# A change to a kernel

A Trainium2 kernel in raw Bass. Each change is traced through the code before it is run; then its result is given, and at the end why.

## The inputs

From the reference program:

~~~python
kernel_name = 'mk_decoder_preln_d2_seqx_r8_f8f5ca'
~~~

The reference program's inputs, by name, type and shape:

~~~text
x: float32 [8, 256, 256]
ctx_2048: float32 [8, 64, 256]
mask_BxS2_ff1: float32 [8, 64]
mask_BxS2_bk0: bool [8, 64]
L0_attn_w_qkv: float32 [256, 6144]
L0_attn_w_o: float32 [2048, 256]
L0_xattn_Wq: float32 [256, 256]
L0_xattn_bq: float32 [256]
L0_xattn_Wk: float32 [256, 256]
L0_xattn_bk: float32 [256]
L0_xattn_Wv: float32 [256, 256]
L0_xattn_bv: float32 [256]
L0_xattn_Wqf: float32 [64, 16]
L0_xattn_Wkf: float32 [64, 16]
L0_xattn_Wo: float32 [256, 256]
L0_xattn_bo: float32 [256]
L0_ffn_weight1: bfloat16 [704, 256]
L0_ffn_weight2: bfloat16 [704, 256]
L0_ffn_weight3: bfloat16 [256, 704]
L1_xattn_norm_w: float32 [256]
L1_xattn_wq: float32 [256, 256]
L1_xattn_wk: float32 [256, 256]
L1_xattn_wv: float32 [256, 256]
L1_xattn_wo: float32 [256, 256]
L1_xattn_wg: float32 [256, 256]
L1_ffn_c_fc: float32 [256, 1024]
L1_ffn_c_proj: float32 [256, 1024]
~~~

## The kernel

This version passes the check below. Parts that the changes do not touch are left out, as marked.

~~~python
from contextlib import ExitStack
import numpy as np
import concourse.bass as bass
from concourse import mybir
F32 = mybir.dt.float32
F16 = mybir.dt.float16
BF16 = mybir.dt.bfloat16
I32 = mybir.dt.int32
ALU = mybir.AluOpType
ACT = mybir.ActivationFunctionType
AX = mybir.AxisListType
RMAX = bass.bass_isa.ReduceOp.max
RADD = bass.bass_isa.ReduceOp.add
P = 128
B, S, D = 8, 256, 256
KT = D // P
ST = S // P
NT = B * ST
H, DH = 16, 128
M = 64
XH, XD = 16, 16
# ... lines 22 to 28 left out
SPLIT_TOP = 64.0
# ... lines 30 to 34 left out
STREAMS = 4
# ... lines 36 to 55 left out
def attention_part(nc, g, block):
    ctx = ExitStack()
    sb = lambda n, s, d=F32: ctx.enter_context(nc.sbuf_tensor(n, s, d))
    sem = g.sem
# ... lines 60 to 66 left out
    BLK = 64
# ... lines 68 to 70 left out
    QB = D // BLK
    FULL = FF // P
# ... lines 73 to 76 left out
    CHUNK = -(-BLOCKS // ROUNDS)
# ... lines 78 to 106 left out
    ctxt = sb("ctx_t", [P, KT, B * M])
# ... lines 108 to 111 left out
    bdk = sb("feature_k", [P, XH // KT * FD])
# ... lines 113 to 115 left out
    k0t = sb("k0_t", [P, KT, B * M])
    vaug = sb("v_aug", [P, NP, 2, XH, XD + 1])
    maski = sb("mask_words", [P, B * M], I32)
# ... lines 119 to 129 left out
    kv_parts = [[t[:, :, 0:XD] for t in kv_heads], [t[:, :, XD:XD + 1] for t in kv_heads]]
# ... lines 131 to 151 left out
    part = [sb("nf4_part0", [P, CHUNK * BLK], BF16), sb("nf4_part1", [P, CHUNK * BLK], BF16)]
# ... lines 153 to 155 left out
    bank = [g.PS[:, b, :] for b in range(8)]
    half2 = lambda ap: ap.rearrange("p (t n) -> p t n", t=2)
    qk_ps = bank[0:2]
    sc_ps = [half2(b) for b in bank[2:4]]
    sc_both = g.PS[:, 2:4, :].rearrange("p b (t n) -> p (b t) n", t=ST)
    xm_ps = [half2(b) for b in bank[4:6]]
    m_ps = bank[6]
# ... lines 163 to 168 stand in the diff
    mv_ready = sem("mv_ready")
    veps_ready = sem("veps_ready")
    rstd_ready = sem("rstd_ready")
    xn_ready = sem("xn_ready")
    xnt_full = sem("xnt_full")
    xnh_ready = sem("xnh_ready")
    xnl_ready = sem("xnl_ready")
# ... lines 176 to 182 left out
    whi_ready = sem("whi_ready")
    wlo_ready = sem("wlo_ready")
# ... lines 185 to 267 left out
    def _(sp):
# ... lines 269 to 312 left out
        def by_column(t, flat):
            places = []
            for n in range(2):
                at = n * FULL * QB
# ... lines 317 to 320 left out
            at = (2 * FULL + 1) * QB
            places.append((t[:, at:at + KT * R3].rearrange("p (k j) -> p k j", k=KT),
# ... lines 323 to 368 left out
    def _(pool):
# ... lines 370 to 387 left out
        def kept_bias(a):
            rows = slice(a * M, (a + 1) * M)
            own = vaug[rows, :, a, :, 0:XD]
            shape = [M, NP, XH, XD]
            nc.gpsimd.tensor_tensor(own, bv0[rows, :].rearrange("p (h e) -> p h e", e=XD).unsqueeze(1).broadcast_to(shape),
                                    keep0[rows, :].unsqueeze(2).unsqueeze(3).broadcast_to(shape),
                                    ALU.mult).then_inc(bias_kept, 1)
            pool.wait_ge(bias_kept, 2 * a + 1)
            nc.gpsimd.tensor_copy(vaug[rows, :, a, :, XD:XD + 1],
                                  keep0[rows, :].unsqueeze(2).unsqueeze(3).broadcast_to([M, NP, XH, 1])).then_inc(
# ... lines 398 to 400 left out
        nc.gpsimd.memset(g.v1[:, :, :, :, :], 0.0).then_inc(cleared, 1)
        pool.wait_ge(second_loads, 48)
        pool.wait_ge(cleared, 3)
        kept_bias(0)
        rstd_of(1)
        pool.wait_ge(rstd_ready, 2)
        kept_bias(1)
# ... lines 408 to 413 stand in the diff
        def step(i, c, h, nth, r):
            st, s1_ = Step(i, c), Step(i, c - 1)
            un = (st.u + 1) % 2
            for a in range(2):
                if preps(i, c, 2 + a):
                    pool.wait_ge(whi_ready, h * 2 + (3 + a))
                    weights_lo(un, a)
# ... lines 421 to 438 left out
    def _(act):
        def split_hi(u, h, a):
            for s in (2 * a, 2 * a + 1):
                last = nc.scalar.activation(wst[:, u, s, :], wst[:, u, s, :], ACT.Copy, scale=wsc[:, u, s:s + 1])
            last.then_inc(wscaled, 1)
            act.wait_ge(wscaled, h * 2 + (1 + a))
            nc.scalar.activation(whi[:, u, 2 * a:2 * a + 2], wst[:, u, 2 * a:2 * a + 2], ACT.Copy).then_inc(whi_ready, 1)
        def value_out_hi(u):
            nc.scalar.activation(mhi[:, u].rearrange("p k d -> p (k d)"), m_ps, ACT.Copy,
                                 scale=1.0 / SPLIT_TOP).then_inc(mhi_ready, 1)
        def token_half(t):
            act.wait_ge(xnt_full, t + 1)
            nc.scalar.activation(xnh[:, :, t * P:(t + 1) * P],
                                 qk_ps[t % 2][:, 0:KT * P].rearrange("p (k n) -> p k n", k=KT),
                                 ACT.Copy).then_inc(xnh_ready, 1)
# ... lines 454 to 465 left out
        for m in range(KT):
            act.wait_ge(k1_full, m + 1)
            nc.scalar.activation(g.k1t[:, m, :], bank[6 + m], ACT.Copy, scale=float(XD) ** -0.5).then_inc(k1_ready, 1)
        def key_values(q):
            act.wait_ge(kv_full, q + 1)
            for a in range(2):
                rows, cols = slice(a * FD, (a + 1) * FD), slice(a * (XD + 1), (a + 1) * (XD + 1))
                for b in range(2):
                    for e in range(2):
                        last = nc.scalar.activation(
                            g.kv0[rows, 2 * q + b, 4 * e:4 * e + 4, cols],
                            bank[4 + e][rows, 0:4 * 2 * 34].rearrange("p (j b c) -> p j b c", j=4, b=2)[:, :, b, cols],
                            ACT.Copy)
# ... lines 479 to 482 left out
        def score_rows(i, par):
            for s in range(2):
                act.wait_ge(qk_full, i * 2 + s + 1)
                nc.scalar.activation(qk[:, par, s, :], qk_ps[s], ACT.Copy).then_inc(qk_ready, 1)
        for t in range(NT - 2):
# ... lines 488 to 497 left out
            if t % 4 == 1:
                q = t // 4
                act.wait_ge(v1_full, q + 1)
                for a in range(2):
                    rows = slice(a * M, (a + 1) * M)
# ... lines 503 to 513 left out
        def step(i, c, h, nth, r):
# ... lines 515 to 528 left out
            if runs(i, 1):
# ... lines 530 to 533 left out
                nc.scalar.activation(nbias[:, :], nmax[:, :], ACT.Copy, bias=float(np.log(EXP_TOP)),
                                     scale=unscale[:, s1_.u, 0:1]).then_inc(nbias_ready, 1)
# ... lines 536 to 547 left out
            if known(i) and i == KV_HI:
                act.wait_ge(lin_step, 9)
                for n, (kv, hi, _) in enumerate(kv_parts):
                    nc.scalar.activation(hi, kv, ACT.Copy, scale=g.lin_scale[:, 1 + n:2 + n]).then_inc(kv_halves, 1)
            for n in range(2):
                if known(i) and i == ROUNDING[n]:
                    act.wait_ge(tern, 2)
                    nc.scalar.activation(tf[n], tf[n], ACT.Copy, bias=ROUND, scale=trec[:, n:n + 1]).then_inc(tround, 1)
# ... lines 556 to 565 left out
        def gated_weights(w):
            act.wait_ge(wt_full, w + 1)
            nc.scalar.activation(g.w12t[:, w // KT, w % KT, :], bank[w % 2].bitcast(BF16)[:, 0:FF],
                                 ACT.Copy).then_inc(wt_ready, 1)
# ... lines 570 to 579 left out
    def _(dve):
        def statistics(p):
            tiles = range(TP * p, TP * (p + 1))
            dve.wait_ge(x_loaded[p], 16)
            for t in tiles:
                nc.vector.bn_stats(stats[:, t, :], g.X[:, t, :]).then_inc(stats_ready, 1)
# ... lines 586 to 589 left out
            nc.vector.tensor_scalar(rstd[:, TP * p:TP * (p + 1)], mv[:, TP * p:TP * (p + 1), 1], LN_EPS, None,
                                    ALU.add).then_inc(veps_ready, 1)
# ... lines 592 to 594 left out
        def scales(u, h):
# ... lines 596 to 601 left out
            nc.vector.reciprocal(wsc[:, u, :], amall[:, u, :]).then_inc(recip_ready, 1)
# ... lines 603 to 615 left out
        def context_values(p):
# ... lines 617 to 619 left out
            for a in range(2):
                rows = slice(a * M, (a + 1) * M)
                own = vaug[rows, p, a, :, 0:XD]
                nc.vector.scalar_tensor_tensor(out=own, in0=bank[4 + p // 2][rows, p % 2 * D:(p % 2 + 1) * D]
                                               .rearrange("p (h e) -> p h e", e=XD), scalar=keep0[rows, p:p + 1], in1=own,
                                               op0=ALU.mult, op1=ALU.add).then_inc(vaug_ready, 1)
# ... lines 626 to 647 left out
        def block_sums():
            dve.wait_ge(s1_in, 16)
            nc.vector.tensor_reduce(srow[:, :], s1[:, :, :], AX.X, ALU.add).then_inc(nsum_ready, 1)
            nc.vector.tensor_reduce(smax[0:RB, :], s1[:, 0:2, :], AX.X, ALU.max).then_inc(nsum_ready, 1)
# ... lines 652 to 667 left out
        for t in range(NT):
# ... lines 669 to 679 left out
            if t == NT - 1:
                dve.wait_ge(cleared, 2)
                dve.wait_ge(block_max_ready, 3)
                nc.vector.reciprocal(divide[:, 0:BLOCKS], s1t[:, :]).then_inc(divide_ready, 1)
# ... lines 684 to 712 left out
        def level_part(r, k):
            cols = table[:, bass.ds(r * (CHUNK * BLK), CHUNK * BLK)]
            by_block = lambda ap: ap.rearrange("p (b w) -> p b w", w=BLK)
            scale = lambda t: t[:, bass.ds(r * CHUNK, CHUNK)].unsqueeze(2).broadcast_to([P, CHUNK, BLK])
# ... lines 717 to 719 left out
            if k == 0:
                nc.vector.tensor_tensor(by_block(cols), by_block(cols), scale(divide), ALU.mult).then_inc(lv, 1)
# ... lines 722 to 734 left out
            else:
# ... lines 736 to 740 left out
                nc.vector.tensor_tensor(pos[:, :], pos[:, :], neg[:, :], ALU.add).then_inc(lv, 1)
                done(3)
                nc.vector.tensor_tensor(by_block(cols), by_block(pos[:, :]), scale(repeat), ALU.mult).then_inc(lv, 1)
        def first_statistics(p):
            tiles = range(TP * p, TP * (p + 1))
            dve.wait_ge(x_added, STEPS - NP + p + 1)
            for t in tiles:
                nc.vector.bn_stats(stats[:, t, :], g.X[:, t, :]).then_inc(early_stats, 1)
# ... lines 749 to 752 left out
            nc.vector.tensor_scalar(rstd[:, TP * p:TP * (p + 1)], mv[:, TP * p:TP * (p + 1), 1], LN_EPS, None,
                                    ALU.add).then_inc(early_eps, 1)
# ... lines 755 to 760 left out
        def linear_scales():
# ... lines 762 to 768 left out
            nc.vector.scalar_tensor_tensor(out=top(0, 1), in0=top(0, 1), scalar=float(D), in1=top(2, 3), op0=ALU.mult,
                                           op1=ALU.add).then_inc(lin_step, 1)
# ... lines 771 to 774 left out
            nc.vector.reciprocal(lin_rec[:, :], top(2, 5)).then_inc(lin_step, 1)
# ... lines 776 to 783 left out
        def step(i, c, h, nth, r):
            st, s1_, s2 = Step(i, c), Step(i, c - 1), Step(i, c - 2)
            un = (st.u + 1) % 2
            if runs(i, 2):
                dve.wait_ge(exp_ready, i - 1)
                nc.vector.reciprocal(rrow[:, s2.par, :], rowsum[:, s2.par, :]).then_inc(rrh_ready, 1)
                with nc.allow_low_precision("the half that the other half corrects"):
                    nc.vector.reciprocal(rhl[:, s2.par, :, 0], rowsum[:, s2.par, :]).then_inc(rrh_ready, 1)
# ... lines 792 to 803 left out
            if runs(i, 1):
                dve.wait_ge(sc_full, i)
                nc.vector.tensor_reduce(nmax[:, :], sc_both, AX.X, ALU.max, negate=True).then_inc(nmax_ready, 1)
# ... lines 807 to 818 left out
            if runs(i, 2):
# ... lines 820 to 824 left out
                nc.vector.scalar_tensor_tensor(out=csum[:, :], in0=halves[:, :, 0], scalar=unscale[:, s2.u, 1:2],
                                               in1=csraw[:, :], op0=ALU.mult, op1=ALU.add).then_inc(csum_ready, 1)
# ... lines 827 to 871 left out
            if i == TERNARY:
                dve.wait_ge(tsum_in, 16)
                nc.vector.tensor_reduce(tall[:, :], trows[:, :, :].rearrange("p q s -> p s q"), AX.X,
                                        ALU.add).then_inc(tall_ready, 1)
# ... lines 876 to 879 left out
                nc.vector.reciprocal(trec[:, :], g.tscale[:, :]).then_inc(tern, 1)
                nc.vector.tensor_scalar(g.tscale255[:, :], g.tscale[:, 1:2], 1.0 / 255.0, None, ALU.mult)
                dve.wait_ge(mask_loaded, 16)
                nc.vector.tensor_copy(g.maskf[:, :, :], maski[:, :].rearrange("p (b m) -> p b m", m=M)).then_inc(mask_ready, 1)
                dve.wait_ge(mask_ready, 1)
                nc.vector.tensor_reduce(g.anykey[:, :], g.maskf[:, :, :], AX.X, ALU.max).then_inc(mask_ready, 1)
# ... lines 886 to 893 left out
                nc.vector.reciprocal(sprod[:, :], g.unhidden[:, :]).then_inc(hidden, 1)
# ... lines 895 to 899 left out
    def _(pe):
# ... lines 901 to 1005 left out
        def step(i, c, h, nth, r):
# ... lines 1007 to 1018 left out
            if runs(i, 2):
# ... lines 1020 to 1038 left out
                for b in range(2):
                    for t in range(ST):
                        at = (b * ST + t) * 2
# ... lines 1042 to 1068 left out
        def gated_weights(w):
# ... lines 1070 to 1075 left out
            for m in range(FULL):
                at = n * FULL * D + m * D + k * P
                nc.tensor.transpose(bank[w % 2].bitcast(BF16)[:, m * P:(m + 1) * P], table[:, at:at + P], g.identb[:, :])
# ... lines 1079 to 1082 left out
        for q in range(2):
            pe.wait_ge(wt_ready, 3 + q)
            for k in range(3 * q, 3 * q + 3):
                rows = min(P, FF - k * P)
                for n in range(KT):
                    at = k % 3 * D + n * P
                    src = table[:, W3 + n * FF + k * P:W3 + n * FF + k * P + rows]
                    last = nc.tensor.transpose(bank[q].bitcast(BF16)[0:rows, at:at + P], src, g.identb[:, :])
            last.then_inc(wt_full, 1)
    ctx.close()
def streams_part(nc, g, block):
    ctx = ExitStack()
    R = range(B)
    shared_by = lambda made: [made[b % STREAMS] for b in R]
    sb = lambda n, sh, d=F32: shared_by([ctx.enter_context(nc.sbuf_tensor(f"{n}_{s}", sh, d)) for s in range(STREAMS)])
    sem = g.sem
    HK = XH // KT
    xs = [g.X[:, ST * b:ST * (b + 1), :] for b in R]
    xn = sb("xn_stream", [P, ST, D])
    xt = sb("xt_stream", [P, KT, S])
    lin_xt = [g.first_xt[b] if b < STREAMS else xt[b] for b in R]
    ot = sb("ot_stream", [P, KT, S])
# ... lines 1105 to 1111 left out
    den = sb("den_stream", [P, ST, XH])
    shift = sb("shift_stream", [P, ST])
    small = sb("small_stream", [P, 16])
    PA = [g.PS[:, 2 * (b % STREAMS), :] for b in R]
    PB = [g.PS[:, 2 * (b % STREAMS) + 1, :] for b in R]
    both = [g.PS[:, 2 * (b % STREAMS):2 * (b % STREAMS) + 2, :] for b in R]
    tiles = lambda ap: ap.rearrange("p (t n) -> p t n", t=2)
    row_tiles = [slice(P // 2 * r, P // 2 * (r + 1)) for r in range(2)]
    xh = [xt[s][:, 0, :].bitcast(F16).rearrange("p (k n) -> p k n", k=KT) for s in R]
    xl = [xt[s][:, 1, :].bitcast(F16).rearrange("p (k n) -> p k n", k=KT) for s in R]
# ... lines 1122 to 1126 left out
    hl = lambda s, m: flat16(ot[s])[:, m] if m < 4 else flat16(qt[s])[:, m - 4]
# ... lines 1128 to 1131 left out
    pt = [mid[s][:, :] for s in R]
# ... lines 1133 to 1146 left out
    lin_o_full, lin_den, lin_rden, lin_o = (sem(f"lin_{k}") for k in ("o_full", "den", "rden", "o"))
    lin_ot_full, lin_ot, lin_out = (sem(f"lin_{k}") for k in ("ot_full", "ot", "out"))
    ffn_hi = sem("ffn_xt_hi")
    ffn_ab, ffn_tanh, ffn_u, ffn_h, ffn_hh, ffn_hl = (
        stream_sems(f"ffn_{k}") for k in ("ab", "tanh", "u", "h", "h_hi", "h_lo"))
    ffn_out = sem("ffn_out")
    fat_e_full, fat_max, fat_exp, fat_rsum, fat_p = (sem(f"fat_{k}") for k in ("e_full", "max", "exp", "rsum", "p"))
# ... lines 1154 to 1161 stand in the diff
    twot = lambda k: [sem(f"ter_{k}{t}") for t in range(ST)]
    ter_h_full, ter_relu, ter_sq, ter_max, ter_scale = (twot(k) for k in ("h_full", "relu", "sq", "max", "scale"))
    ter_n, ter_nt_full, ter_nt, ter_out = (twot(k) for k in ("n", "nt_full", "nt", "out"))
    ter_first_added = sem("ter_first_added")
    stored = sem("stored")
    NORM = ["stats", "aggr", "eps", "sh", "xn", "lo"]
    ROWS_BY_SCALAR = ("mem", "ter")
    row_shift = {k: sem(f"{k}_row_shift") for k in ROWS_BY_SCALAR}
    def norm_work(layer, after, more):
        return [f"{layer}_stats DVE .66 {after}", f"{layer}_aggr DVE .16", f"{layer}_eps DVE .08", f"{layer}_pow POOL .67",
                *([f"{layer}_sh DVE .12", f"{layer}_xn ACT .98"] if layer in ROWS_BY_SCALAR else [f"{layer}_xn DVE .65"]),
                f"{layer}_turn PE .47"] + [f"{layer}_{w}" for w in more]
    work = norm_work("lin", "", ["bias POOL 1.25 lin_xn", "xt ACT .49 lin_turn"])
    work += ["lin_q PE 1.83", "lin_qt ACT .74", "lin_f0 PE 1.0", "lin_h0 ACT .5 lin_f0", "lin_h1 ACT .5",
             "lin_l0 DVE .61 lin_h0", "lin_l1 DVE .61 lin_h1", "lin_f1 PE 1.0", "lin_h2 ACT .5", "lin_h3 ACT .5",
             "lin_l2 DVE .61 lin_h2", "lin_l3 DVE .61 lin_h3", "lin_o PE 1.5", "lin_den DVE .17", "lin_rden DVE .27",
             "lin_on DVE .75", "lin_ot PE .47", "lin_ote ACT .49", "lin_out PE 1.83", "lin_add DVE .6 lin_out lin_bias"]
    work += norm_work("ffn", "lin_add", ["xt ACT .49", "lo DVE .6"])
    for place in range(2 * FFT + 3):
        for back, part in enumerate(("ab PE .87", "tanh ACT .29", "u DVE .33", "h DVE .39", "hi ACT .32", "lo POOL .64")):
# ... lines 1182 to 1186 left out
                work += [f"ffn_{name}{m} {length} {after}"]
    work += [f"ffn_out PE 3.03 ffn_lo{FFT - 1}", "ffn_add DVE .67"]
    work += norm_work("fat", "ffn_add", ["xt ACT .49", "e PE 1.74 fat_xn"])
    work += ["fat_max DVE .61", "fat_exp ACT .9", "fat_rsum DVE .08", "fat_p DVE .52", "fat_pt PE .45 fat_p fat_xt",
             "fat_pte ACT .49", "fat_out PE 1.83", "fat_add DVE .6"]
    work += norm_work("mem", "fat_add", ["xt ACT .74"])
# ... lines 1193 to 1200 stand in the diff
        work += [f"ter{t}_{w}" for w in ("h PE 1.74" + (" ter0_nte ter0_add" if t else ""), "max DVE 1.13", "m0 DVE .12",
                                         f"relu ACT 1.0 ter{t}_max", f"c0 DVE .24 ter{t}_m0", "c1 DVE .08",
                                         f"sq ACT 1.04 ter{t}_relu ter{t}_c1", "n DVE .6", "nt PE .45", "nte ACT .91",
                                         "out PE .9", "add DVE .4")]
    turns = turns_by_engine(work)
    def in_turns(eng, stage):
# ... lines 1207 to 1213 left out
    by_head = lambda s: prob[s].rearrange("p (h m) -> p h m", m=M)
    norms = {"lin": lin, "ffn": ffn, "fat": fat, "mem": mem, "ter": ter}
    tile_of = lambda layer: int(layer[3:])
# ... lines 1217 to 1223 left out
    def _(pool):
        def stage(s, name, layer, part):
            if part == "pow":
                ln = norms[layer]
                pool.wait_ge(ln["veps"], nth_norm(layer, s))
                nc.gpsimd.tensor_tensor(rstd[s][:, :], rstd[s][:, :], g.neg_half[:, 0:ST], ALU.pow).then_inc(
                    ln["rstd"], 1)
            elif layer == "ffn":
                m = int(part[2:])
                rows = min(P, FF - m * P)
# ... lines 1234 to 1244 stand in the diff
                nc.gpsimd.tensor_tensor(xs[s][:, :, :], xs[s][:, :, :], g.bo0[:, :, :], ALU.add).then_inc(
                    bias_added, 1)
        in_turns("POOL", stage)
    @block.scalar
    def _(act):
        def stage(s, name, layer, part):
            if part == "xn":
                act.wait_ge(row_shift[layer], n[s])
                for t in range(ST):
                    last = nc.scalar.activation(xn[s][:, t, :], xs[s][:, t, :], ACT.Identity, bias=shift[s][:, t:t + 1],
                                                scale=rstd[s][:, t:t + 1])
                last.then_inc(norms[layer]["xn"], 1)
            elif part == "xt":
                ln = norms[layer]
                act.wait_ge(ln["xt_full"], nth_norm(layer, s))
                if layer in ("lin", "fat"):
                    nc.scalar.activation(xt[s][:, :, :], tiles(PA[s]), ACT.Copy).then_inc(ln["xt_ready"], 1)
                elif layer == "mem":
                    for k in range(KT):
                        last = nc.scalar.activation(xt[s][:, k, :], tiles(PA[s])[:, k, :], ACT.Copy,
                                                    scale=g.normw[:, k:k + 1])
                    last.then_inc(mem["xt_ready"], 1)
                else:
                    nc.scalar.activation(xh[s], tiles(PA[s]), ACT.Copy).then_inc(ffn_hi if layer == "ffn" else ter_hi, 1)
            elif name == "lin_qt":
                act.wait_ge(lin_q_full, n[s])
                for m in range(KT):
                    last = nc.scalar.activation(qt[s][:, m, :], tiles(PB[s])[:, m, :], ACT.Identity,
                                                bias=g.bq_scaled[:, m:m + 1], scale=g.lin_scale[:, 0:1])
                last.then_inc(lin_q, 1)
            elif layer == "lin" and part.startswith("h"):
                j = int(part[1:])
                act.wait_ge(lin_f_full[j // 2], n[s])
                nc.scalar.activation(qh[s][:, 2 * j:2 * j + 2, :], tiles((PA, PB)[j % 2][s]), ACT.Relu).then_inc(lin_fh[j], 1)
            elif name == "lin_ote":
                act.wait_ge(lin_ot_full, n[s])
                nc.scalar.activation(ot[s][:, :, :], tiles(PA[s]), ACT.Copy).then_inc(lin_ot, 1)
            elif layer == "ffn" and part.startswith("tanh"):
# ... lines 1283 to 1285 left out
                nc.scalar.activation(ht[s][0:rows, m, :], (PB, PA)[m % 2][s][0:rows, 0:S], ACT.Tanh,
                                     scale=0.5).then_inc(ffn_tanh[s], 1)
            elif layer == "ffn" and part.startswith("hi"):
# ... lines 1289 to 1291 left out
                nc.scalar.activation(hh[s][0:rows, m, :], ht[s][0:rows, m, :], ACT.Copy).then_inc(ffn_hh[s], 1)
# ... lines 1293 to 1298 left out
            elif name == "fat_pte":
                act.wait_ge(fat_pt_full, n[s])
                nc.scalar.activation(attt[s], tiles(PA[s]), ACT.Copy).then_inc(fat_pt, 1)
            elif name == "mem_qt":
                act.wait_ge(mem_q_full, n[s])
                nc.scalar.activation(qt[s][:, :, :], tiles(PB[s]), ACT.Copy).then_inc(mem_q, 1)
            elif name == "mem_ge":
                act.wait_ge(mem_g_full, n[s])
                nc.scalar.activation(gate[s][:, :, :], tiles(PA[s]), ACT.Tanh, scale=0.5).then_inc(mem_g, 1)
            elif part == "exp":
                t = tile_of(layer)
                act.wait_ge(mem_sub[t], n[s])
                nc.scalar.activation(prob[s], prob[s], ACT.Exp).then_inc(mem_exp[t], 1)
            elif part == "pte":
                t = tile_of(layer)
# ... lines 1314 to 1324 stand in the diff
                nc.scalar.activation(hid[s], both[s].rearrange("p b n -> p (b n)"), ACT.Relu,
                                     scale=g.tscale[:, 0:1]).then_inc(ter_relu[t], 1)
            elif part == "sq":
                t = tile_of(layer)
                act.wait_ge(ter_relu[t], n[s])
                act.wait_ge(ter_scale[t], n[s])
                nc.scalar.activation(hid[s], hid[s], ACT.Square, scale=small[s][:, 7:8]).then_inc(ter_sq[t], 1)
            elif part == "nte":
                t = tile_of(layer)
                act.wait_ge(ter_nt_full[t], n[s])
                nc.scalar.activation(numt[s], PA[s].bitcast(F16), ACT.Copy).then_inc(ter_nt[t], 1)
        in_turns("ACT", stage)
    @block.vector
    def _(dve):
        heads = lambda ap: ap.rearrange("p (h e) -> p h e", e=XD)
        spread = lambda ap: ap.unsqueeze(2).broadcast_to([P, XH, XD])
        scores = lambda s: both[s].rearrange("p b (h m) -> p (b h) m", m=M)
        with_sums = lambda bank: bank[:, 0:XH * (XD + 1)].rearrange("p (h c) -> p h c", c=XD + 1)
        nc.vector.tensor_tensor(g.mask4[:, :], g.headmask[:, 0:4], g.headmask[:, 4:8], ALU.add).then_inc(mask4_ready, 1)
        dve.wait_ge(mask4_ready, 1)
        before = {"ffn": lin["added"], "fat": ffn["added"], "mem": fat["added"], "ter": mem["added"]}
        def norm_stage(s, layer, part):
# ... lines 1347 to 1359 left out
            elif part == "eps":
                dve.wait_ge(norm_step[s], s // STREAMS * 2 * len(norms) + 2 * nth)
                if layer == "mem":
                    nc.vector.tensor_scalar(rstd[s][:, :], mv[s][:, :, 1], 1.0 + 1e-6, LN_EPS * 1e-6, ALU.mult,
                                            ALU.add).then_inc(ln["veps"], 1)
                else:
                    nc.vector.tensor_scalar(rstd[s][:, :], mv[s][:, :, 1], LN_EPS, None, ALU.add).then_inc(
# ... lines 1367 to 1377 left out
            elif part == "lo" and layer in ("ffn", "ter"):
                dve.wait_ge(ffn_hi if layer == "ffn" else ter_hi, n[s])
                nc.vector.tensor_tensor(xl[s], tiles(PA[s]), xh[s], ALU.subtract).then_inc(ln["xt_ready"], 1)
        def add_bank(s, full, bank, layer):
            dve.wait_ge(full, n[s])
            nc.vector.tensor_tensor(xs[s][:, :, :], xs[s][:, :, :], tiles(bank[s]), ALU.add).then_inc(
                norms[layer]["added"], 1)
        def stage(s, name, layer, part):
            if part in NORM:
                norm_stage(s, layer, part)
            elif layer == "lin" and part[0] == "l" and part != "lo":
                j = int(part[1:])
                dve.wait_ge(lin_fh[j], n[s])
                nc.vector.scalar_tensor_tensor(out=ql[s][:, 2 * j:2 * j + 2, :], in0=tiles((PA, PB)[j % 2][s]), scalar=0.0,
                                               in1=qh[s][:, 2 * j:2 * j + 2, :], op0=ALU.max,
                                               op1=ALU.subtract).then_inc(lin_f[j], 1)
            elif name == "lin_den":
                dve.wait_ge(lin_o_full, n[s])
                for t, bank in enumerate((PA[s], PB[s])):
                    last = nc.vector.tensor_scalar(den[s][:, t, :], with_sums(bank)[:, :, XD], g.lin_scale[:, 3:4], None,
                                                   ALU.add)
                last.then_inc(lin_den, 1)
            elif name == "lin_rden":
                dve.wait_ge(lin_den, n[s])
                nc.vector.reciprocal(den[s][:, :, :], den[s][:, :, :]).then_inc(lin_rden, 1)
            elif name == "lin_on":
                dve.wait_ge(lin_rden, n[s])
                for t, bank in enumerate((PA[s], PB[s])):
                    last = nc.vector.scalar_tensor_tensor(out=heads(xn[s][:, t, :]), in0=with_sums(bank)[:, :, 0:XD],
                                                          scalar=g.lin_scale[:, 4:5], in1=spread(den[s][:, t, :]),
# ... lines 1408 to 1412 left out
            elif name == "ffn_add":
                dve.wait_ge(ffn_out, n[s])
                nc.vector.scalar_tensor_tensor(out=xs[s][:, :, :], in0=tiles(PB[s]), scalar=g.unhidden[:, :],
                                               in1=xs[s][:, :, :], op0=ALU.mult, op1=ALU.add).then_inc(ffn["added"], 1)
            elif layer == "ffn" and part.startswith("u"):
# ... lines 1418 to 1420 left out
                nc.vector.scalar_tensor_tensor(out=ht[s][0:rows, m, :], in0=ht[s][0:rows, m, :], scalar=1.0,
                                               in1=(PB, PA)[m % 2][s][0:rows, 0:S], op0=ALU.add,
                                               op1=ALU.mult).then_inc(ffn_u[s], 1)
            elif layer == "ffn" and part.startswith("h"):
# ... lines 1425 to 1427 left out
                nc.vector.scalar_tensor_tensor(out=ht[s][0:rows, m, :], in0=ht[s][0:rows, m, :],
                                               scalar=g.half_hidden[0:rows, :],
                                               in1=(PB, PA)[m % 2][s][0:rows, S:2 * S], op0=ALU.mult,
                                               op1=ALU.mult).then_inc(ffn_h[s], 1)
            elif name == "fat_max":
                dve.wait_ge(fat_e_full, n[s])
                nc.vector.tensor_reduce(small[s][:, 0:2], tiles(PB[s]), AX.X, ALU.max, negate=True).then_inc(fat_max, 1)
            elif name == "fat_rsum":
                dve.wait_ge(fat_exp, n[s])
                nc.vector.reciprocal(small[s][:, 2:4], small[s][:, 2:4]).then_inc(fat_rsum, 1)
# ... lines 1438 to 1445 left out
            elif name == "mem_kbd":
                for k in range(KT):
                    last = nc.vector.tensor_tensor(
                        kbd[s][:, k], g.k1t[:, k, M * s:M * (s + 1)].unsqueeze(1).broadcast_to([P, HK // 2, M]),
                        g.mask4[:, :].unsqueeze(2).broadcast_to([P, HK // 2, M]), ALU.mult)
                last.then_inc(mem_kbd, 1)
            elif name == "mem_go":
                dve.wait_ge(mem_out, n[s])
                nc.vector.scalar_tensor_tensor(out=gate[s][:, :, :], in0=gate[s][:, :, :], scalar=1.0, in1=tiles(PB[s]),
                                               op0=ALU.add, op1=ALU.mult).then_inc(mem_go, 1)
            elif name == "mem_add":
                dve.wait_ge(mem_go, n[s])
                nc.vector.scalar_tensor_tensor(out=xs[s][:, :, :], in0=gate[s][:, :, :], scalar=0.5, in1=xs[s][:, :, :],
                                               op0=ALU.mult, op1=ALU.add).then_inc(mem["added"], 1)
            elif layer in ("mem0", "mem1"):
                memory_stage(s, tile_of(layer), part)
            elif layer in ("ter0", "ter1"):
                ternary_stage(s, tile_of(layer), part)
        def memory_stage(s, t, part):
            if part == "max":
                dve.wait_ge(mem_s_full[t], n[s])
                nc.vector.tensor_reduce(den[s][:, t, :], scores(s), AX.X, ALU.max).then_inc(mem_max[t], 1)
            elif part == "sub":
# ... lines 1469 to 1480 stand in the diff
                nc.vector.tensor_reduce(small[s][:, 4:5], both[s], AX.XY, ALU.max).then_inc(
                    ter_max[t], 1)
            elif part == "m0":
                dve.wait_ge(ter_max[t], n[s])
                nc.vector.tensor_scalar(small[s][:, 5:6], small[s][:, 4:5], g.tscale[:, 0:1], float(np.sqrt(1e-5)),
                                        ALU.mult, ALU.max).then_inc(ter_step[s], 1)
            elif part == "c0":
                dve.wait_ge(ter_step[s], s // STREAMS * 3 * ST + 3 * t + 1)
                nc.vector.reciprocal(small[s][:, 6:7], small[s][:, 5:6]).then_inc(ter_step[s], 1)
# ... lines 1490 to 1495 left out
            elif part == "n":
                dve.wait_ge(ter_sq[t], n[s])
                nc.vector.tensor_scalar(num[s], hid[s], ROUND, -ROUND, ALU.add, ALU.add).then_inc(ter_n[t], 1)
            elif part == "add":
                dve.wait_ge(ter_step[s], s // STREAMS * 3 * ST + 3 * t + 3)
                dve.wait_ge(ter_out[t], n[s])
                last = nc.vector.scalar_tensor_tensor(out=xs[s][:, t, :], in0=PB[s][:, 0:D],
                                                      scalar=small[s][:, 9 + t:10 + t], in1=xs[s][:, t, :],
                                                      op0=ALU.mult, op1=ALU.add)
                last.then_inc(ter["added"] if t == ST - 1 else ter_first_added, 1)
        in_turns("DVE", stage)
    @block.tensor
    def _(pe):
# ... lines 1509 to 1526 left out
        def stage(s, name, layer, part):
            if part == "turn":
                pe.wait_ge(norms[layer]["xn"], nth_norm(layer, s))
                turn_xn(PA, s).then_inc(norms[layer]["xt_full"], 1)
# ... lines 1531 to 1534 left out
            elif name in ("lin_f0", "lin_f1"):
# ... lines 1536 to 1541 left out
                for a in range(2):
                    for r, rows in enumerate(row_tiles):
                        m = 2 * r + a
                        last = nc.tensor.matmul(tiles((PA, PB)[r][s])[:, a, :], g.bdq[rows, m * P:(m + 1) * P],
                                                qt[s][rows, k, :], start=True, stop=True)
                last.then_inc(lin_f_full[k], 1)
            elif name == "lin_o":
                for j in range(4):
                    pe.wait_ge(lin_f[j], n[s])
                for t in range(ST):
                    for j in range(XH // 2):
                        last = pair_matmuls(nc, (PA, PB)[t][s][:, j * 34:(j + 1) * 34],
# ... lines 1554 to 1556 left out
            elif name == "lin_ot":
                pe.wait_ge(lin_o, n[s])
                turn_xn(PA, s).then_inc(lin_ot_full, 1)
            elif name == "lin_out":
                pe.wait_ge(lin_ot, n[s])
                tokens_first(PB[s], ot[s], g.wo0).then_inc(lin_out, 1)
            elif layer == "ffn" and part.startswith("ab"):
# ... lines 1564 to 1569 left out
                bank = (PB, PA)[m % 2][s]
# ... lines 1571 to 1593 left out
            elif name == "fat_pt":
                pe.wait_ge(fat["xt_ready"], n[s])
                pe.wait_ge(fat_p, n[s])
                for i in range(KT):
                    for j in range(KT):
                        last = nc.tensor.transpose(tiles(PA[s])[:, j, i * P:(i + 1) * P],
                                                   att[s][:, i, j * P:(j + 1) * P], g.ident[:, :])
                last.then_inc(fat_pt_full, 1)
            elif name == "fat_out":
                pe.wait_ge(fat_pt, n[s])
                tokens_first(PB[s], xt[s], attt[s]).then_inc(fat_out, 1)
            elif name == "mem_q":
                pe.wait_ge(mem["xt_ready"], n[s])
                features_first(PB[s], g.wq1, xt[s]).then_inc(mem_q_full, 1)
            elif name == "mem_g":
                tokens_first(PA[s], xt[s], g.wg1).then_inc(mem_g_full, 1)
            elif name == "mem_out":
                pe.wait_ge(mem_o[1], n[s])
                tokens_first(PB[s], ot[s], g.wo1).then_inc(mem_out, 1)
            elif layer in ("mem0", "mem1"):
                memory_stage(s, tile_of(layer), part)
            elif layer in ("ter0", "ter1"):
                ternary_stage(s, tile_of(layer), part)
        def memory_stage(s, t, part):
            if part == "s":
# ... lines 1619 to 1622 left out
                else:
                    pe.wait_ge(mem_o[0], n[s])
                for bank, rows in zip((PA[s], PB[s]), row_tiles):
                    nc.tensor.matmul(bank.rearrange("p (h m) -> p h m", m=M), g.ones[rows, :],
                                     g.maskb[rows, s:s + 1, :].broadcast_to([P // 2, HK, M]),
                                     start=True, stop=False)
                for k in range(KT):
                    for r, rows in enumerate(row_tiles):
                        last = nc.tensor.matmul(tiles((PA, PB)[r][s])[:, k, :], qt[s][rows, k, t * P:(t + 1) * P],
                                                kbd[s][rows, k].rearrange("p h m -> p (h m)"), start=False,
# ... lines 1633 to 1639 stand in the diff
                                               prob[s][:, at:at + P], g.ident[:, :])
                last.then_inc(mem_pt_full[t], 1)
            elif part == "o":
# ... lines 1643 to 1651 stand in the diff
                if t == 0:
                    pe.wait_ge(ter["xt_ready"], n[s])
                else:
                    pe.wait_ge(ter_nt[0], n[s])
                    pe.wait_ge(ter_first_added, n[s])
                for hf in range(2):
                    for k in range(KT):
                        for half, x in enumerate((xh[s], xl[s])):
                            last = nc.tensor.matmul((PA, PB)[hf][s], x[:, k, t * P:(t + 1) * P],
# ... lines 1661 to 1663 left out
            elif part == "nt":
                pe.wait_ge(ter_n[t], n[s])
                for j in range(F2T):
                    last = nc.tensor.transpose(PA[s].bitcast(F16)[:, j * P:(j + 1) * P], num[s][:, j * P:(j + 1) * P],
# ... lines 1668 to 1675 left out
        in_turns("PE", stage)
    ctx.close()
def turns_by_engine(work):
    names, engine, length, after = [], [], [], []
# ... lines 1680 to 1685 left out
        after.append([j for d in before or names[-2:-1] for j in made[d]])
# ... lines 1687 to 1696 left out
    nth = {(b, e): sum(engine[i] == e for i in early) if b < STREAMS else 0 for b in range(B) for e in ENGINES}
# ... lines 1698 to 1723 left out
def decoder(nc, a, out):
# ... lines 1725 to 1727 left out
    sb = lambda n, s, d=F32: ctx.enter_context(nc.sbuf_tensor(n, s, d))
# ... lines 1729 to 1736 left out
    g.sem = part_sem
# ... lines 1738 to 1741 left out
    g.X = sb("X", [P, NT, D])
# ... lines 1743 to 1746 left out
    g.kv0 = sb("kv0", [P, B, XH // 2, 34])
    halves = B * XH * 17
# ... lines 1749 to 1753 left out
    g.kvh, g.kvl = (flat[:, n * B * XH * 17:(n + 1) * B * XH * 17].rearrange("p (b j c) -> p b j c", j=XH // 2, c=34)
                    for n in range(2))
    g.lin_scale = sb("lin_scale", [P, 5])
    g.bq_scaled = sb("bq0_scaled", [P, KT])
    g.k1t = sb("k1_t", [P, KT, B * M])
    g.v1 = sb("v1", [P, B, XH // 2, 2, XD])
# ... lines 1760 to 1765 stand in the diff
    g.w3t = sb("w3_t", [P, FFT, D], BF16)
    g.unhidden = sb("hidden_unscale", [P, 1])
    g.half_hidden = sb("half_hidden_scale", [P, 1])
    g.t1 = sb("ternary1", [P, KT, F2], F16)
    g.t2 = sb("ternary2_t", [P, F2T, D], F16)
    g.tscale = sb("ternary_scale", [P, 2])
# ... lines 1772 to 1785 left out
    g.headmask = table("headmask", XH // KT)
# ... lines 1787 to 1789 left out
    g.PS = ctx.enter_context(nc.psum_tensor("banks", [P, 8, 512], F32))
# ... lines 1791 to 1796 left out
def kernel(**inputs):
# ... lines 1798 to 1800 left out
    def block_diagonal(w):
        out = np.zeros((XH // KT, XD, XH // KT, FD), w.dtype)
        for h in range(XH // KT):
# ... lines 1804 to 1806 left out
    head_of_row = np.arange(P)[:, None] // XD == np.arange(XH // KT)[None, :]
    host = {
        "x_d": x["x"],
        "ctx_t": x["ctx_2048"].reshape(B * M, D).T,
# ... lines 1811 to 1837 left out
~~~

## The check

Each version is built for the chip and then run in the instruction-level simulator with its race detector on. The run must end, and the outputs must be finite and agree with the reference within bounds. A version can fail by a data race, a semaphore race, a deadlock, NaN or inf, wrong values, a read of memory that it has not written, or a refusal by the build. The simulator fills memory that was never written with NaN and refuses most reads of bytes that still belong to an earlier tile.

## Change 1, to the kernel above

~~~diff
--- before.py
+++ after.py
@@ -163,6 +163,7 @@
     cs_ps = bank[7]
     w_loaded = [sem("w_loaded0"), sem("w_loaded1")]
     x_loaded = [sem(f"x_loaded{p}") for p in range(NP)]
+    own_ones_set = sem("own_ones_set")
     consts_ready, ident_clear, ident_ready = sem("consts_ready"), sem("ident_clear"), sem("ident_ready")
     late_loads, mask_loaded = sem("late_loads"), sem("mask_loaded")
     stats_ready = sem("stats_ready")
@@ -408,6 +409,11 @@
         rstd_of(2)
         nc.gpsimd.memset(g.kv0[:, :, :, :], 0.0).then_inc(cleared, 1)
         rstd_of(3)
+        nc.gpsimd.memset(g.own_ones[:, :, :], 0.0).then_inc(own_ones_set, 1)
+        for a in range(2):
+            pool.wait_ge(own_ones_set, a + 1)
+            nc.gpsimd.memset(g.own_ones[a * M:(a + 1) * M, a, :], 1.0).then_inc(own_ones_set, 1)
+        pool.wait_ge(own_ones_set, 3)
         for a in range(2):
             pool.wait_ge(whi_ready, a + 1)
             weights_lo(0, a)
@@ -1154,8 +1160,8 @@
     fat_pt_full, fat_pt, fat_out = (sem(f"fat_{k}") for k in ("pt_full", "pt", "out"))
     mem_q_full, mem_q, mem_g_full, mem_g, mem_kbd = (sem(f"mem_{k}") for k in ("q_full", "q", "g_full", "g", "kbd"))
     two = lambda k: [sem(f"mem_{k}{t}") for t in range(ST)]
-    mem_s_full, mem_max, mem_sub, mem_exp, mem_sum, mem_rden, mem_pn = (
-        two(k) for k in ("s_full", "max", "sub", "exp", "sum", "rden", "pn"))
+    mem_s_full, mem_max, mem_sub, mem_exp, mem_rden = (
+        two(k) for k in ("s_full", "max", "sub", "exp", "rden"))
     mem_pt_full, mem_pt, mem_o_full, mem_o = (two(k) for k in ("pt_full", "pt", "o_full", "o"))
     mem_out, mem_go = (sem(f"mem_{k}") for k in ("out", "go"))
     ter_hi = sem("ter_xt_hi")
@@ -1193,8 +1199,8 @@
     work += ["mem_q PE 1.8", "mem_kbd DVE .67 fat_add", "mem_g PE 1.74 mem_xt", "mem_qt ACT .49 mem_q", "mem_ge ACT .49 mem_g"]
     for t in range(ST):
         work += [f"mem{t}_{w}" for w in ("s PE 1.19" + (" mem_qt mem_kbd mem_ge" if t == 0 else ""),
-                                         "max DVE 1.13", "sub DVE 1.14", "exp ACT .96", "sum DVE 1.13", "rd DVE .17",
-                                         "pn POOL 1.86", "pt PE 1.02", "pte ACT .92", "o PE .58", "ote ACT .36")]
+                                         "max DVE 1.13", "sub DVE 1.14", "exp ACT .96", "pt PE 1.02", "pte ACT .92",
+                                         "o PE 1.16", "rs DVE .42", "on DVE .42")]
     work += ["mem_out PE 1.83", "mem_go DVE .6", "mem_add DVE .6"]
     work += norm_work("ter", "mem_add", ["xt ACT .49", "lo DVE .6"])
     for t in range(ST):
@@ -1234,11 +1240,6 @@
                 pool.wait_ge(ffn_hh[s], nth_tile(s, m))
                 nc.gpsimd.tensor_tensor(hl(s, m)[0:rows], ht[s][0:rows, m, :], hh[s][0:rows, m, :],
                                         ALU.subtract).then_inc(ffn_hl[s], 1)
-            elif part == "pn":
-                t = tile_of(layer)
-                pool.wait_ge(mem_rden[t], n[s])
-                nc.gpsimd.tensor_tensor(by_head(s), by_head(s), den[s][:, t, :].unsqueeze(2).broadcast_to([P, XH, M]),
-                                        ALU.mult).then_inc(mem_pn[t], 1)
             elif name == "lin_bias":
                 if s >= STREAMS:
                     pool.wait_ge(lin["xn"], nl[s])
@@ -1314,11 +1315,6 @@
                 act.wait_ge(mem_pt_full[t], n[s])
                 nc.scalar.activation(pt[s], both[s].rearrange("p b n -> p (b n)"),
                                      ACT.Copy).then_inc(mem_pt[t], 1)
-            elif layer in ("mem0", "mem1") and part == "ote":
-                t = tile_of(layer)
-                act.wait_ge(mem_o_full[t], n[s])
-                nc.scalar.activation(ot[s][:, :, t * P:(t + 1) * P], PA[s][:, 0:KT * P].rearrange("p (k n) -> p k n", k=KT),
-                                     ACT.Copy, scale=g.anykey[:, s:s + 1]).then_inc(mem_o[t], 1)
             elif part == "relu":
                 t = tile_of(layer)
                 act.wait_ge(ter_max[t], n[s])
@@ -1469,12 +1465,15 @@
                 dve.wait_ge(mem_max[t], n[s])
                 nc.vector.tensor_tensor(by_head(s), scores(s), den[s][:, t, :].unsqueeze(2).broadcast_to([P, XH, M]),
                                         ALU.subtract).then_inc(mem_sub[t], 1)
-            elif part == "sum":
-                dve.wait_ge(mem_exp[t], n[s])
-                nc.vector.tensor_reduce(den[s][:, t, :], by_head(s), AX.X, ALU.add).then_inc(mem_sum[t], 1)
-            elif part == "rd":
-                dve.wait_ge(mem_sum[t], n[s])
-                nc.vector.reciprocal(den[s][:, t, :], den[s][:, t, :]).then_inc(mem_rden[t], 1)
+            elif part == "rs":
+                dve.wait_ge(mem_o_full[t], n[s])
+                nc.vector.reciprocal(xt[s][:, t, :], PA[s][:, KT * P:2 * KT * P]).then_inc(mem_rden[t], 1)
+            elif part == "on":
+                dve.wait_ge(mem_rden[t], n[s])
+                by_tile = lambda ap: ap.rearrange("p (k n) -> p k n", k=KT)
+                nc.vector.scalar_tensor_tensor(out=ot[s][:, :, t * P:(t + 1) * P], in0=by_tile(PA[s][:, 0:KT * P]),
+                                               scalar=g.anykey[:, s:s + 1], in1=by_tile(xt[s][:, t, :]), op0=ALU.mult,
+                                               op1=ALU.mult).then_inc(mem_o[t], 1)
         def ternary_stage(s, t, part):
             if part == "max":
                 dve.wait_ge(ter_h_full[t], n[s])
@@ -1633,7 +1632,7 @@
                                                 stop=k == KT - 1)
                 last.then_inc(mem_s_full[t], 1)
             elif part == "pt":
-                pe.wait_ge(mem_pn[t], n[s])
+                pe.wait_ge(mem_exp[t], n[s])
                 for j in range(XH // 2):
                     at = (j % 4 // 2 * 4 + j // 4 * 2 + j % 2) * P
                     last = nc.tensor.transpose((PA, PB)[j // 4][s][:, j % 4 * P:(j % 4 + 1) * P],
@@ -1643,9 +1642,9 @@
                 pe.wait_ge(mem_pt[t], n[s])
                 for j in range(XH // 2):
                     rows = slice(j % 4 * 2 * XD, (j % 4 + 1) * 2 * XD)
-                    last = nc.tensor.matmul(PA[s][rows, j // 4 * P:(j // 4 + 1) * P],
-                                            g.v1[:, s, j].rearrange("p a e -> p (a e)"), pt[s][:, j * P:(j + 1) * P],
-                                            start=True, stop=True)
+                    for at, values in ((j // 4, g.v1[:, s, j]), (KT + j // 4, g.own_ones[:, :, :])):
+                        last = nc.tensor.matmul(PA[s][rows, at * P:(at + 1) * P], values.rearrange("p a e -> p (a e)"),
+                                                pt[s][:, j * P:(j + 1) * P], start=True, stop=True)
                 last.then_inc(mem_o_full[t], 1)
         def ternary_stage(s, t, part):
             if part == "h":
@@ -1760,6 +1759,7 @@
     g.maskf = sb("mask_words_f", [P, B, M])
     g.maskb = sb("mask_bias", [P, B, M], BF16)
     g.ones = sb("ones", [P, P], BF16)
+    g.own_ones = sb("own_ones", [P, 2, XD])
     g.mask4 = sb("headmask4", [P, 4])
     g.anykey = sb("any_key", [P, B])
     g.w12t = sb("w12_t", [P, 2, KT, FF], BF16)
~~~

### Trace

1. The hunks, in order.
- Line 163: new semaphore `own_ones_set`.
- Line 408: GpSimd memsets fill `g.own_ones` with 0.0, then 1.0 on partitions `a*M:(a+1)*M`, slot `a`.
- Line 1154: `mem_sum` and `mem_pn` go; `mem_rden` stays.
- Line 1193: the work list drops `sum`, `rd`, `pn`, `ote` and adds `rs`, `on` on DVE.
- Line 1234: the Pool stage `pn` goes.
- Line 1314: the ACT stage `ote` goes; it read `PA[s]` and incremented `mem_o[t]`.
- Line 1469: DVE `rs` reads `PA[s][:, 256:512]` and writes `xt[s][:, t, :]`; `on` writes `ot[s]` and increments `mem_o[t]`.
- Line 1633: the PE stage `pt` waits on `mem_exp[t]`.
- Line 1643: the PE stage `o` gains a matmul with `g.own_ones` into blocks `KT + j // 4` of `PA[s]`.
- Line 1760: `g.own_ones` is `[128, 2, 16]` fp32, 128 bytes a partition.

2. The memsets. The zero fill brings `own_ones_set` to 1. Trip a=0 waits for 1, writes partitions 0:64, slot 0, and brings it to 2. Trip a=1 waits for 2, writes partitions 64:128, slot 1, and brings it to 3. The Trainium skill, "GPSIMD Engine Reference", says consecutive Pool instructions are no barrier between cores; here each overwrite has a wait on the previous completion. Each wait value has one possible history, so no semaphore race arises. All 32 elements of all partitions are written.

3. Is `g.own_ones` complete before the PE reads it in `streams_part`? `pool.wait_ge(own_ones_set, 3)` holds every later Pool instruction. In the streams, the Pool `pow` stage of the `mem` norm increments `ln["rstd"]`; `sh`, `xn`, `turn`, `xt`, `mem_q` and on to `o` follow by waits. The wait on `rstd` is in the omitted lines 1367 to 1377. The Pool wait at 3 puts the writes ahead of that chain.

4. Stage dispatch. Pool no longer receives `pn`. On DVE, `rs` and `on` are not in `NORM`; layer `mem0` or `mem1` reaches `memory_stage`. PE part `o` is unchanged in name. No printed line still names `mem_sum` or `mem_pn`. Each work item follows the previous one by default (`names[-2:-1]`), so `mem1_s` follows `mem0_on` and `mem_out` follows `mem1_on`, which match the waits `mem_o[0]` and `mem_o[1]`.

5. Waits removed: Pool on `mem_rden`, ACT on `mem_o_full`, DVE on `mem_exp` and `mem_sum`, PE on `mem_pn`. The new chain is `mem_exp` (ACT) → `pt` → `mem_pt_full` → `pte` → `mem_pt` → `o` → `mem_o_full` → `rs` → `mem_rden` → `on` → `mem_o`. Each semaphore has one incrementing engine and one increment per stream and tile, so the values `n[s]` still fit. `pt` overwrites both banks; their last reader `sub` comes before `exp` by `act.wait_ge(mem_sub[t], n[s])`. `den[s][:, t, :]` is now only written by `max` and read by `sub`, ordered by `mem_max`.

6. The `o` loop by hand.
- j=0: rows 0:32, columns 0:128 (values) and 256:384 (ones).
- j=1: rows 32:64, same columns.
- j=4: rows 0:32, columns 128:256 and 384:512.
- j=7: rows 96:128, columns 128:256 and 384:512.
All 128 × 512 fp32 elements of bank `PA[s]` are written, ending at byte 2048. Both operands are fp32 SBUF with K=128 and 32 stationary columns: `g.v1[:, s, j]` is `[128, 2, 16]`, as is `g.own_ones`.

7. Does a later `start=True` spoil an earlier result in the same bank and quadrant? The Trainium skill, "PSUM — Partial Sum Buffer", says such a matmul clears the written-bits, not the data. Every matmul here has `start=True, stop=True` and accumulates nothing, so each overwrites its own columns only. The writes differ in column tile, not row tile, since all use partitions 0:128 of the operands. `last` is the final ones matmul, and that page says matmuls complete in program order, so `mem_o_full[t]` covers all sixteen.

8. The arithmetic. `prob[s][:, at:at + P]` holds two heads of 64 keys, so after the transpose `pt` has head a on partitions `a*64:(a+1)*64`. `g.v1` is zero-filled; its fill is in the omitted lines 503 to 513, under `rows = slice(a * M, (a + 1) * M)`. With `g.own_ones`, output row `a*16 + e` is the sum over head a's 64 keys, in the same row and token column as the value result two blocks to the left. `by_tile(xt[s][:, t, :])` and `by_tile(PA[s][:, 0:256])` are both `[128, 2, 128]`, so block k meets block `KT + k`. `on` computes value × `anykey` × 1/sum, the same product as before. The max was subtracted per head, so each sum is at least about 1 and at most 64, and the reciprocal is finite.

9. The new write to `xt[s]`: are its readers finished? In the `mem` layer `mem_q` and `mem_g` read `xt[s]` on the PE, both halves. `rs` at t=0 overwrites `xt[s][:, 0, :]`. `mem_q` increments `mem_q_full`, ACT waits on it for `mem_qt`, and the `s` stage lists `mem_qt mem_kbd mem_ge` as predecessors; its t=0 waits are in the omitted lines 1619 to 1622. `mem_g` increments `mem_g_full`, and `mem_ge` waits on it. Independently of those lines, `mem_g` precedes `s` and `o` in the PE's order, and matmuls complete in program order, so `dve.wait_ge(mem_o_full[t], n[s])` comes after both reads. The stages `s` and `o` at t=1 read `qt`, `kbd`, `pt`, not `xt`.

10. The next writer of `xt[s]` is the `ter` stage `xt`, through `xh[s]`, and `lo` through `xl[s]`. `on` at t=1 increments `mem_o[1]`; `mem_out`, `mem_go`, `mem_add`, the `ter` norm and `xt_full` follow by waits. `on` at t=0 is ahead of `s` at t=1 by `mem_o[0]`. Both reads of `xt` end first.

11. Neighbours on DVE. `on` reads what `rs` wrote; `dve.wait_ge(mem_rden[t], n[s])` closes the same-engine read after write. Each instruction has one PSUM tensor input, fp32, and writes SBUF; the SBUF operands start at partition 0.

12. Bank conflicts on `PA[s]`. ACT `pte` reads it before `o` (`mem_pt`). `rs` and `on` are both DVE. The next PE write is `s` at t=1, behind `mem_o[0]`, or the `ter` `turn`, behind the chain of step 10. `ot[s]` was last read by `ffn_out` through `hl`, which `ffn_add` waits on long before.

13. Space. The growth is 128 bytes and one semaphore, against four semaphores removed; the total cannot be formed.

14. Weighing. No printed line shows a fault. The riskiest new access is the write of `rs` into `xt[s][:, 0, :]`, closed by `dve.wait_ge(mem_o_full[t], n[s])` with the PE's completion order. Next is the PE read of `g.own_ones`, closed by `pool.wait_ge(own_ones_set, 3)`. The changed turn order rests on omitted lines of `turns_by_engine`. The version is expected to pass.

Verdict before the run: it passes the check (chance of passing: 85 in 100).

### Result

The version passed the check.

## Why change 1 passed

A near version failed with a data race:

~~~text
RaceCondition: Serialization hazard (Pool instruction with Q7 core 0 writing SBUF partitions 64-79 then Pool instruction with Q7 core 4 writing SBUF partitions 64-79): the earlier instruction is Pool instruction #28 and engine Pool is only synchronized with Pool instructions through #27 when the current instruction issues; two Q7 cores both reading, or both writing, the same 16 SBUF partitions at the same time can corrupt data and hang the Pool engine (seen on trn2 hardware). Make the Pool engine wait for the earlier instruction's completion before it issues the current one.
Earlier instruction:
[cut]
~~~

From that version to this one:

~~~diff
--- before.py
+++ after.py
@@ -414,4 +414,5 @@
             pool.wait_ge(own_ones_set, a + 1)
             nc.gpsimd.memset(g.own_ones[a * M:(a + 1) * M, a, :], 1.0).then_inc(own_ones_set, 1)
+        pool.wait_ge(own_ones_set, 3)
         for a in range(2):
             pool.wait_ge(whi_ready, a + 1)
~~~

The weak place was on the Pool queue, right after the new memsets. Trip a=1 writes `g.own_ones[a * M:(a + 1) * M, a, :]`, partitions 64:128. The next Pool work is `weights_lo(0, a)`, behind `pool.wait_ge(whi_ready, a + 1)`, which counts ScalarE work and says nothing about that memset. `pool.wait_ge(own_ones_set, 3)` holds Pool until all three memsets have completed.

Without that line the run stopped. The message has Q7 core 0 and then core 4 writing partitions 64-79, with Pool synchronized through #27 while #28 is open. Instruction #28 is likely the a=1 memset, and the later one is likely the first of `weights_lo`, whose body is not printed.

The deciding rule comes from the message: two different Q7 cores must not both write, or both read, the same 16 partitions without a completion wait. The message speaks of partitions, not bytes.

The kernel before the change appears to fence a similar start at partition 64: `pool.wait_ge(rstd_ready, 2)` stands before `kept_bias(1)`. The body of `rstd_of`, which likely increments `rstd_ready`, and what follows the last write inside `kept_bias` are left out. Neither version was run on the chip.

The trace in hindsight. The right line was credited for another reason. Steps 3 and 14 tied `pool.wait_ge(own_ones_set, 3)` to the PE read of `g.own_ones`; the near run shows it first guards the next Pool instruction. Step 2 checked the memsets against each other but never against `weights_lo`. Whether the PE read needs that wait: not run.

One sentence of step 5 is too wide: `den[s][:, t, :]` is written only by `max` and read only by `sub` within the memory stages, while `lin_den` and `lin_rden` also write it and `lin_on` reads it.

Steps 5, 9 and 11 closed other risks. Steps 3, 8, 9 and 12 rested partly on left-out lines: the `rstd` wait, the fill of `g.v1`, the turn order, and the last reader of `ot[s]`. The pass settles these for the simulator, and the space total of step 13 for the build.

To carry over. When a change adds a GpSimd instruction that starts at a partition other than 0, check the Pool instructions before and after it, even those on other tensors, for a wait on a Pool completion semaphore. A wait on another engine's semaphore did not satisfy the race detector here.
